# A change to a kernel

A Trainium2 kernel in Tile for eight cores. Each change is traced through the code before it is run; then its result is given, and at the end why.

## The inputs

From the reference program:

~~~python
kernel_name = 'mk_decoder_preln_d1_seqx_r8_758483'
~~~

The reference program's inputs, by name, type and shape, before any split over the cores:

~~~text
x: bfloat16 [16, 56, 128]
ctx_768: bfloat16 [16, 1500, 96]
L0_attn_W_qkv: bfloat16 [128, 384]
L0_attn_b_qkv: bfloat16 [384]
L0_attn_W_out: bfloat16 [128, 128]
L0_attn_b_out: bfloat16 [128]
L0_xattn_Wq: bfloat16 [128, 1024]
L0_xattn_Wkv: bfloat16 [96, 2048]
L0_xattn_Wproj: bfloat16 [1024, 128]
L0_xattn_bproj: bfloat16 [128]
L0_ffn_gate_w: bfloat16 [8, 128]
L0_ffn_ln_gamma: bfloat16 [128]
L0_ffn_ln_beta: bfloat16 [128]
L0_ffn_fc1s: bfloat16 [8, 512, 128]
L0_ffn_b1s: bfloat16 [8, 512]
L0_ffn_fc2s: bfloat16 [8, 128, 512]
L0_ffn_b2s: bfloat16 [8, 128]
~~~

## The kernel

This version passes the check below.

~~~python
import numpy as np
import ml_dtypes
import concourse.bass as bass
from concourse import mybir
F32 = mybir.dt.float32
BF = mybir.dt.bfloat16
FH = mybir.dt.float16
ALU = mybir.AluOpType
ACTF = mybir.ActivationFunctionType
AX = mybir.AxisListType
ENG = mybir.EngineType
EPS = 1e-5
ALL = [list(range(8))]
TIE = 2.0 ** -37
LO, HI = 1e-25, 1e18
def input_shard_spec():
    m = ("core_a", "core_b", "hbm")
    return {
        "x": (m, None, None),
        "ctx_768": (m, None, None),
        "L0_xattn_Wq": (None, m),
        "L0_xattn_Wproj": (m, None),
        "L0_ffn_fc1s": (m, None, None),
        "L0_ffn_fc2s": (m, None, None),
        "L0_ffn_b1s": (m, None),
    }
def _consts():
    p = np.arange(128)
    c = np.zeros((128, 16), np.float32)
    for j in range(4):
        c[:, j] = ((p // 8) % 4 == j)
    c[:, 4] = p < 127
    c[:, 5] = p == 127
    c[:, 6] = p % 64 < 56
    q = p % 64
    for e in range(8):
        c[:, 8 + e] = ((q < 24) & (q % 8 == e)) * 1.0 - ((q >= 32) & (q < 56) & ((q - 32) % 8 == e)) + ((q >= 56) & (q < 60))
    t = np.arange(896)
    idx = np.stack([-(t // 128) * 128 * TIE, -(t % 128) * TIE]).astype(ml_dtypes.bfloat16)
    own = np.zeros((8, 128, 128), np.float32)
    for r in range(8):
        i = 112 * r + np.where(p < 64, np.minimum(p, 55), 56 + np.minimum(p - 64, 55))
        for h in (0, 64):
            own[r, h:h + 24], own[r, h + 56:h + 58] = 1, 1
            own[r, h + 58], own[r, h + 59] = (i // 128) * 128 * TIE, (i % 128) * TIE
    own = own.astype(ml_dtypes.bfloat16)
    eo = np.zeros((128, 2, 56), np.float16)
    for b in range(2):
        for s in range(56):
            eo[64 * b + s, s % 2, 28 * b + s // 2] = 1
    return c, idx, own, eo
def kernel(tc, ins, outs):
    nc = tc.nc
    V, S, G, T, SY = nc.vector, nc.scalar, nc.gpsimd, nc.tensor, nc.sync
    out = outs[0]
    ins = {k: v[tuple(slice(None) for _ in v.shape)] for k, v in ins.items()}
    cnp, inp, onp, enp = _consts()
    ctab = nc.inline_tensor(cnp, name="ctab")
    itab = nc.inline_tensor(inp, name="itab")
    otab = nc.inline_tensor(onp, name="otab")
    etab = nc.inline_tensor(enp.reshape(128, 112), name="etab")
    with tc.sbuf_pool(name="sb", bufs=1) as sb, tc.psum_pool(name="ps", bufs=1) as ps, \
            tc.manual_schedule(engines={ENG.PE, ENG.DVE, ENG.Activation, ENG.SP, ENG.Pool}):
        def t(shape, dt, name, tag=None, bufs=None):
            return sb.tile(shape, dt, name=name, tag=tag or name, bufs=bufs or 1)
        def psS(name, shape=(128, 2, 512), dt=F32):
            return ps.tile(list(shape), dt, name=name, tag="S", bufs=2)
        def psO(i, name, shape=(128, 512), dt=F32):
            return ps.tile(list(shape), dt, name=name, tag=f"O{i}", bufs=1)
        def psM(shape, dt, name):
            return ps.tile(shape, dt, name=name, tag="M", bufs=2)
        def gather(dst, src):
            with tc.collective(replica_groups=ALL, shared_outs=[dst], sems=1) as cc:
                (rv,) = cc.sems
                cc.remote_dma_broadcast_einops(dst, src, remote_sem=rv, repeat="R p f -> S p R f")
                cc.wait_inc(rv, 16, acquire=[dst])
        xs = t([128, 128], BF, "xs")
        xflat = ins["x"].rearrange("b s d -> (b s) d")
        V.memset(xs[96:128, :], 0.0)
        wz = t([128, 512], BF, "wz")
        V.memset(wz[:], 0.0)
        def warm(dst, n, cols=512):
            for _ in range(n):
                T.matmul(dst[:, 0:cols], lhsT=wz[:, 0:128], rhs=wz[:, 0:cols], start=True, stop=True)
        SY.dma_start(xs[0:64, :], xflat[0:64])
        S.dma_start(xs[64:120, :], xflat[56:112])
        cst = t([128, 16], F32, "cst")
        SY.dma_start(cst[:], ctab[:, :])
        wqkv = t([128, 384], BF, "wqkv")
        S.dma_start(wqkv[:], ins["L0_attn_W_qkv"][:, :])
        wq2 = t([128, 128], BF, "wq2")
        SY.dma_start(wq2[:], ins["L0_xattn_Wq"][:, :])
        wp2 = t([128, 128], BF, "wp2")
        SY.dma_start(wp2[:], ins["L0_xattn_Wproj"][:, :])
        S.preload_act_table(ACTF.Exp)
        ident = t([128, 128], BF, "ident")
        V.memset(ident[:], 1.0)
        rows = t([3, 128], BF, "rows")
        rowp = t([1, 256], BF, "rowp")
        G.affine_select(out=ident[:], in_=ident[:], pattern=[[-1, 128]], compare_op=ALU.is_equal, fill=0.0, base=0, channel_multiplier=1)
        G.dma_start(rows[:], ins["L0_attn_b_qkv"].rearrange("(a b) -> a b", a=3))
        y1 = [t([125, 12, 97], BF, f"y{b}") for b in range(2)]
        G.memset(y1[0][:, :, 96:97], 1.0)
        G.memset(y1[1][:, :, 96:97], 1.0)
        P1 = t([128, 904], BF, "P1")
        G.memset(P1[:, 896:904], 1.0)
        pid = G.partition_id()
        identf = t([128, 128], F32, "identf")
        G.tensor_copy(identf[:], ident[:])
        identh = t([128, 128], FH, "identh")
        mhalf = t([128, 1], F32, "mhalf")
        V.memset(mhalf[:], -0.5)
        onesf = t([128, 128], BF, "onesf")
        G.memset(onesf[:], 1.0)
        ones1 = t([1, 128], BF, "ones1")
        V.memset(ones1[:], 1.0)
        v9 = t([128, 16, 9], FH, "v9")
        V.memset(v9[:], 0.0)
        V.memset(v9[0:56, :, 8:9], 1.0)
        V.memset(v9[64:120, :, 8:9], 1.0)
        oT = t([96, 16, 2, 64], FH, "oT")
        V.memset(oT[:, :, :, 56:64], 0.0)
        V.tensor_copy(identh[:], ident[:])
        wout = t([128, 128], BF, "wout")
        ysrc = [ins["ctx_768"][b].rearrange("(p t) c -> p t c", t=12) for b in range(2)]
        SY.dma_start(y1[0][0:112, :, 0:96], ysrc[0][0:112])
        SY.dma_start(y1[0][112:125, :, 0:96], ysrc[0][112:125])
        SY.dma_start(wout[:], ins["L0_attn_W_out"][:, :])
        f1 = t([128, 4, 128], BF, "f1")
        SY.dma_start(f1[:], ins["L0_ffn_fc1s"][0].rearrange("(c p) d -> p c d", p=128))
        f2 = t([128, 512], BF, "f2")
        SY.dma_start(f2[:], ins["L0_ffn_fc2s"][0])
        g8 = t([8, 128], BF, "g8")
        SY.dma_start(g8[:], ins["L0_ffn_gate_w"][:, :])
        rows2 = t([2, 128], BF, "rows2")
        SY.dma_start(rows2[0:1, :], ins["L0_ffn_ln_gamma"].unsqueeze(0))
        SY.dma_start(rows2[1:2, :], ins["L0_ffn_ln_beta"].unsqueeze(0))
        SY.dma_start(y1[1][0:112, :, 0:96], ysrc[1][0:112])
        SY.dma_start(y1[1][112:125, :, 0:96], ysrc[1][112:125])
        b1r = t([128, 512], BF, "b1r")
        SY.dma_start(b1r[:], ins["L0_ffn_b1s"][0].partition_broadcast(128))
        wk2 = t([96, 128], BF, "wk2")
        wv2 = t([96, 128], BF, "wv2")
        G.dma_start(wk2[:], ins["L0_xattn_Wkv"][:, bass.ds(pid * 128, 128)])
        def norm(src, tag, mid=None):
            st = t([128, 6], F32, tag + "st")
            mv = t([128, 2], F32, tag + "mv")
            ve = t([128, 1], F32, tag + "ve")
            rs = t([128, 1], F32, tag + "rs")
            V.bn_stats(st[:], src)
            V.bn_aggr(mv[:], st[:])
            V.tensor_scalar(ve[:], mv[:, 1:2], EPS, None, op0=ALU.add)
            G.tensor_tensor(rs[:], ve[:], mhalf[:], ALU.pow)
            if mid is not None:
                mid()
            xn = t([128, 128], FH, tag + "xn")
            V.tensor_scalar(xn[:], src, mv[:, 0:1], rs[:], op0=ALU.subtract, op1=ALU.mult)
            return xn
        xn = norm(xs[:], "l1")
        G.dma_start(wv2[:], ins["L0_xattn_Wkv"][:, bass.ds(pid * 128 + 1024, 128)])
        G.dma_start(rowp[:, 0:128], ins["L0_attn_b_out"].unsqueeze(0))
        G.dma_start(rowp[:, 128:256], ins["L0_xattn_bproj"].unsqueeze(0))
        w0 = psS("w0")[:, 0, :]
        warm(w0, 8)
        warm(w0, 1, 256)
        pr = psS("pr", (128, 3), BF)
        T.transpose(pr[:], rows[:], ident[0:3, 0:3])
        cols = t([128, 5], F32, "cols")
        S.copy(cols[:, 0:3], pr[:])
        cq = t([128, 1], F32, "cq")
        S.activation(cq[:], cols[:, 0:1], ACTF.Copy, scale=cst[:, 3:4])
        pt = psM([128, 128], FH, "pt1")
        T.transpose(pt[:], xn[:], identh[:])
        xnT = t([128, 128], FH, "xnT")
        V.tensor_copy(xnT[:], pt[:])
        warm(w0, 1, 256)
        pq_ = psM([128, 128], F32, "pq_")
        T.matmul(pq_[:], lhsT=wqkv[:, 0:128], rhs=xnT[:], start=True, stop=True)
        pk_ = psO(0, "pk_", (128, 128))
        T.matmul(pk_[:], lhsT=wqkv[:, 128:256], rhs=xnT[:], start=True, stop=True)
        pq2 = psO(1, "pq2", (128, 128))
        T.matmul(pq2[:], lhsT=wqkv[:, 0:128], rhs=xnT[:], start=True, stop=True)
        pv = psM([128, 128], F32, "pv")
        T.matmul(pv[:], lhsT=xnT[:], rhs=wqkv[:, 256:384], start=True, stop=True)
        qm = t([128, 3, 128], FH, "qm")
        qm3 = t([128, 128], FH, "qm3")
        kT = t([128, 128], FH, "kT")
        V.scalar_tensor_tensor(out=qm[:], in0=pq_[:].unsqueeze(1).to_broadcast([128, 3, 128]), scalar=cols[:, 0:1],
                               in1=cst[:, 0:3].unsqueeze(2).to_broadcast([128, 3, 128]), op0=ALU.add, op1=ALU.mult)
        S.activation(kT[:], pk_[:], ACTF.Identity, bias=cols[:, 1:2])
        S.activation(qm3[:], pq2[:], ACTF.Identity, scale=cst[:, 3:4], bias=cq[:])
        V.tensor_scalar(v9[:, :, 0:8], pv[:].rearrange("p (h d) -> p h d", d=8), cst[:, 6:7], None, op0=ALU.mult)
        warm(w0, 3)
        for half in range(2):
            s1 = psS(f"s1{half}")
            for g2 in range(2):
                g = half * 2 + g2
                gr = slice(32 * g, 32 * g + 32)
                for b in range(2):
                    T.matmul(s1[64 * b:64 * b + 64, g2, 0:168].rearrange("p (j q) -> p j q", j=3),
                             lhsT=kT[gr, 64 * b:64 * b + 64], rhs=qm[gr, :, 64 * b:64 * b + 56], start=True, stop=True)
                    T.matmul(s1[64 * b:64 * b + 64, g2, 168:224],
                             lhsT=kT[gr, 64 * b:64 * b + 64], rhs=qm3[gr, 64 * b:64 * b + 56], start=True, stop=True)
            S.activation(P1[:, half * 448:half * 448 + 448].rearrange("p (g c) -> p g c", g=2), s1[:, :, 0:224], ACTF.Exp)
        w1 = psO(1, "w1")
        warm(w1, 3)
        o1 = psM([128, 16, 9], F32, "o1")
        for h in range(16):
            for b in range(2):
                T.matmul(o1[64 * b:64 * b + 64, h, :], lhsT=P1[64 * b:64 * b + 64, h * 56:h * 56 + 64],
                         rhs=v9[64 * b:64 * b + 64, h, :], start=True, stop=True)
        gm = t([8, 1], F32, "gm")
        gc = t([8, 128], F32, "gc")
        gT = t([128, 8], F32, "gT")
        py0 = psS("py0", (96, 2, 8, 128), BF)
        def y0t(lo, hi):
            for k in range(lo, hi):
                T.transpose(py0[:, k // 6, k % 6, 0:125], y1[0][:, k, 0:96], ident[0:125, 0:125])
        pw = psM([128, 320], BF, "pw")
        T.transpose(pw[:, 0:128], wq2[:], ident[:])
        T.transpose(pw[:, 128:224], wk2[:], ident[0:96, 0:96])
        T.transpose(pw[:, 224:320], wv2[:], ident[0:96, 0:96])
        wT = t([128, 320], BF, "wT")
        S.copy(wT[:], pw[:])
        y0t(0, 4)
        warm(w1, 1)
        rcall = t([128, 30], F32, "rcall")
        rc1 = rcall[:, 0:16]
        V.reciprocal(rc1, o1[:, :, 8])
        on1 = t([128, 16, 8], FH, "on1")
        V.tensor_tensor(on1[:], o1[:, :, 0:8], rc1.unsqueeze(2).to_broadcast([128, 16, 8]), ALU.mult)
        pam = [psO(i, f"pam{i}") for i in range(2)]
        aw = t([128, 2, 96], FH, "aw")
        mw = t([96, 2, 128], FH, "mw")
        for i in range(2):
            r = slice(64 * i, 64 * i + 64)
            T.matmul(pam[i][:, 0:96], lhsT=wT[r, 0:128], rhs=wT[r, 128:224], start=True, stop=True)
            S.copy(aw[:, i, :], pam[i][:, 0:96])
        awa = t([128, 8, 192], FH, "awa")
        mwa = t([96, 8, 256], FH, "mwa")
        gather(awa[:], aw[:].rearrange("p a c -> p (a c)"))
        V.reduce_sum(gm[:], g8[:], axis=AX.X)
        V.tensor_scalar(gc[:], g8[:], 128.0, gm[:], op0=ALU.mult, op1=ALU.subtract)
        pa = psM([128, 128], FH, "pa")
        T.transpose(pa[:], on1[:].rearrange("p h d -> p (h d)"), identh[:])
        aT = t([128, 128], FH, "aT")
        V.tensor_scalar(aT[:], pa[:], cols[:, 2:3], float(1.0 / np.sqrt(128.0)), op0=ALU.add, op1=ALU.mult)
        y0t(4, 8)
        po = psM([128, 128], F32, "po")
        T.matmul(po[:], lhsT=ones1[:], rhs=rowp[:, 0:128], start=True, stop=False)
        T.matmul(po[:], lhsT=aT[:], rhs=wout[:], start=False, stop=True)
        x1 = t([128, 128], F32, "x1")
        V.tensor_tensor(x1[:], po[:], xs[:], ALU.add)
        y0t(8, 12)
        pgx = psM([128, 512], F32, "pgx")
        pgc = pgx[:, 0:8]
        T.transpose(pgc, gc[:], identf[0:8, 0:8])
        S.mul(gT[:], pgc, 1.0 / 128.0)
        for i in range(2):
            r = slice(64 * i, 64 * i + 64)
            T.matmul(pam[i][0:96, 128:256], lhsT=wT[r, 224:320], rhs=wp2[r, :], start=True, stop=True)
        yT = [t([97, 12, 128], BF, f"yT{b}") for b in range(2)]
        for i in range(2):
            S.copy(mw[:, i, :], pam[i][0:96, 128:256])
        S.copy(yT[0][0:96, :, 0:125].rearrange("p (a k) c -> p a k c", a=2), py0[:, :, 0:6, 0:125])
        C1 = t([128, 128], FH, "C1")
        G.affine_select(out=C1[:], in_=ident[:], pattern=[[0, 128]], compare_op=ALU.not_equal, fill=-1.0, base=-127, channel_multiplier=1)
        warm(pgx[:, 128:512], 1, 384)
        def mid():
            py = psO(0, "py10", (96, 6, 128), BF)
            for k in range(6):
                T.transpose(py[:, k, 0:125], y1[1][:, k, 0:96], ident[0:125, 0:125])
            V.tensor_copy(yT[1][0:96, 0:6, 0:125], py[:, :, 0:125])
        xn2 = norm(x1[:], "l2", mid)
        gather(mwa[:], mw[:].rearrange("p a c -> p (a c)"))
        pr2 = psM([128, 2], BF, "pr2")
        T.transpose(pr2[:], rows2[:], ident[0:2, 0:2])
        S.copy(cols[:, 3:5], pr2[:])
        LW = t([128, 128], FH, "LW")
        fT = t([128, 1024], FH, "fT")
        fraw = t([128, 512], BF, "fraw")
        fw = t([128, 8, 1024], FH, "fw")
        pf = psS("pf", (128, 2, 1024), BF)
        for c in range(4):
            T.transpose(pf[:, 0, 128 * c:128 * c + 128], f1[:, c, :], ident[:])
        for c in range(4):
            T.transpose(pf[:, 1, 128 * c:128 * c + 128], f2[:, 128 * c:128 * c + 128], ident[:])
        S.copy(fraw[:], pf[:, 0, 0:512])
        py11 = psO(1, "py11", (96, 6, 128), BF)
        for k in range(6):
            T.transpose(py11[:, k, 0:125], y1[1][:, 6 + k, 0:96], ident[0:125, 0:125])
        S.copy(yT[1][0:96, 6:12, 0:125], py11[:, :, 0:125])
        warm(pgx[:, 128:512], 1, 256)
        pt2 = psM([128, 128], FH, "pt2")
        T.transpose(pt2[:], xn2[:], identh[:])
        xn2T = t([128, 128], FH, "xn2T")
        V.tensor_copy(xn2T[:], pt2[:])
        qT = [[t([96, 448], FH, f"qT{b}{i}") for i in range(2)] for b in range(2)]
        def queries(b, i, eng):
            pq = psM([96, 448], F32, f"pq{b}{i}") if b == 0 else psO(i, f"pq{b}{i}", (96, 448))
            for k in range(8):
                h = 8 * i + k
                T.matmul(pq[:, k * 56:k * 56 + 56], lhsT=awa[:, h // 2, 96 * (h % 2):96 * (h % 2) + 96],
                         rhs=xn2T[:, 64 * b:64 * b + 56], start=True, stop=True)
            (eng.copy if eng is S else eng.tensor_copy)(qT[b][i][:], pq[:])
        queries(0, 0, V)
        queries(0, 1, S)
        V.tensor_copy(fT[:, 512:1024], pf[:, 1, 0:512])
        b2r = t([128, 1024], BF, "b2r")
        G.memset(b2r[:], 0.0)
        SY.dma_start(b2r[0:1, :], ins["L0_ffn_b2s"].rearrange("e d -> (e d)").unsqueeze(0))
        EO = t([128, 112], FH, "EO")
        SY.dma_start(EO[:], etab[:, :])
        spa = t([128, 8, 112], BF, "spa")
        G.memset(spa[:], 1.0)
        for h in (0, 64):
            SY.dma_start(spa[h + 56:h + 58].rearrange("p r f -> p (r f)"), itab[:, :])
        own = t([128, 128], BF, "own")
        G.dma_start(own[:], otab[bass.ds(pid, 1)].rearrange("r p f -> (r p) f"))
        sel = [t([128, 128], BF, f"sel{e}") for e in range(8)]
        EF = t([128, 112], F32, "EF")
        G.tensor_copy(EF[:], EO[:])
        hs = [t([128, 4, 2, 64], FH, f"hs{i}") for i in range(4)]
        for i in range(4):
            G.memset(hs[i][:, :, :, 56:64], 0.0)
        def side(i):
            if i in (0, 1):
                queries(1, i, V)
            if i == 2:
                V.tensor_scalar(LW[:], C1[:], cols[:, 3:4], None, op0=ALU.mult)
                V.tensor_copy(LW[:, 127:128], cols[:, 4:5])
            if i == 5:
                pf3 = psM([128, 512], F32, "pf3")
                T.matmul(pf3[:], lhsT=LW[:], rhs=fraw[:], start=True, stop=True)
                V.scalar_tensor_tensor(out=fT[:, 0:512], in0=b1r[:], scalar=cst[:, 5:6], in1=pf3[:], op0=ALU.mult, op1=ALU.add)
                gather(fw[:], fT[:])
        on1b = t([128, 3, 96], FH, "on1b")
        on = [t([128, 7, 96], FH, f"on{b}") for b in range(2)]
        rc = [[rcall[:, 16 + 7 * b + 4 * i:20 + 7 * b + 3 * i] for i in range(2)] for b in range(2)]
        oo = {}
        Ps = {}
        def smm(b, k):
            s2 = psS(f"s2{b}_{k}")
            for i in range(2):
                T.matmul(s2[0:125, i, 0:448], lhsT=yT[b][0:96, k, 0:125], rhs=qT[b][i][:], start=True, stop=True)
            P = t([125, 896], BF, f"P{b}_{k}", tag="P", bufs=5)
            S.activation(P[:].rearrange("p (a c) -> p a c", a=2), s2[0:125, :, 0:448], ACTF.Exp, scale=0.125)
            Ps[b, k] = P
        def pvmm(b, k):
            if k == 0:
                oo[b] = [psO(i, f"oo{b}{i}") if b == 0 else psM([128, 512], F32, f"oo{b}{i}") for i in range(2)]
            P = Ps.pop((b, k))
            for j in range(7):
                bank, col = (0, j) if j < 4 else (1, j - 4)
                T.matmul(oo[b][bank][:, col * 97:col * 97 + 97], lhsT=P[:, 128 * j:128 * j + 128], rhs=y1[b][:, k, :],
                         start=(k == 0 and j in (0, 4)), stop=(k == 11), skip_group_check=True)
        def normalize(b):
            for i, lo, n in ((0, 0, 4), (1, 4, 3)):
                o3 = oo[b][i][:, 0:97 * n].rearrange("p (j c) -> p j c", c=97)
                V.reciprocal(rc[b][i], o3[:, :, 96])
                V.tensor_tensor(on[b][:, lo:lo + n, :], o3[:, :, 0:96], rc[b][i].unsqueeze(2).to_broadcast([128, n, 96]), ALU.mult)
        pend = []
        for i in range(24):
            b, k = divmod(i, 12)
            smm(b, k)
            pend.append((b, k))
            lag = 2
            while len(pend) > lag:
                pvmm(*pend.pop(0))
                if pend[0] == (1, 0):
                    normalize(0)
            side(i)
            if i == 16:
                tc.mark_branch_hint_location("guard", hint=0, engines=[ENG.PE])
        pot0 = psO(0, "pot0", (96, 896), FH)
        for j in range(7):
            T.transpose(pot0[:, 128 * j:128 * j + 128], on[0][:, j, :], identh[:])
        V.tensor_copy(oT[:, :, 0, 0:56], pot0[:].rearrange("p (h s) -> p h s", s=56))
        for bk in pend:
            pvmm(*bk)
        w2 = psS("w2")[:, 0, :]
        warm(w2, 1)
        o3 = [oo[1][i][:, 0:97 * n].rearrange("p (j c) -> p j c", c=97) for i, n in ((0, 4), (1, 3))]
        for i in range(2):
            V.reciprocal(rc[1][i], o3[i][:, :, 96])
        for j in range(3):
            S.activation(on1b[:, j, :], o3[1][:, j, 0:96], ACTF.Copy, scale=rc[1][1][:, j:j + 1])
        V.tensor_tensor(on[1][:, 0:4, :], o3[0][:, :, 0:96], rc[1][0].unsqueeze(2).to_broadcast([128, 4, 96]), ALU.mult)
        ck = t([128, 30], F32, "ck")
        cnt = t([128, 1], F32, "cnt")
        flag = t([1, 1], mybir.dt.int32, "flag")
        V.tensor_scalar(ck[:], rcall[:], LO, HI, op0=ALU.max, op1=ALU.min)
        V.scalar_tensor_tensor(out=ck[:], in0=ck[:], scalar=1.0, in1=rcall[:], op0=ALU.mult, op1=ALU.is_equal, accum_out=cnt[:])
        pota = psO(1, "pota", (96, 512), FH)
        for j in range(4):
            T.transpose(pota[:, 128 * j:128 * j + 128], on[1][:, j, :], identh[:])
        V.tensor_copy(oT[:, 0:9, 1, 0:56], pota[:, 0:504].rearrange("p (h s) -> p h s", s=56))
        potb = psS("potb", (96, 512), FH)
        for j in range(3, 7):
            T.transpose(potb[:, 128 * j - 384:128 * j - 256], on[1][:, 3, :] if j == 3 else on1b[:, j - 4, :], identh[:])
        S.copy(oT[:, 9:16, 1, 0:56], potb[:, 120:512].rearrange("p (h s) -> p h s", s=56))
        S.preload_act_table(ACTF.Gelu_apprx_tanh)
        pfl = psM([1, 1], F32, "pfl")
        T.matmul(pfl[:], lhsT=cnt[:], rhs=mhalf[:], start=True, stop=True)
        V.tensor_scalar(flag[:], pfl[:], 1924.0, 2.0, op0=ALU.add, op1=ALU.mult)
        px = psM([128, 128], F32, "px")
        x2 = t([128, 128], F32, "x2")
        T.matmul(px[:], lhsT=ones1[:], rhs=rowp[:, 128:256], start=True, stop=False)
        for h in range(16):
            T.matmul(px[:], lhsT=oT[:, h].rearrange("p b s -> p (b s)"), rhs=mwa[:, h // 2, 128 * (h % 2):128 * (h % 2) + 128], start=False, stop=(h == 15))
        bad = nc.values_load(flag[0:1, 0:1], min_val=0, max_val=7680)
        def stable():
            for b in range(2):
                G.memset(yT[b][96:97], 1.0)
            sc = t([128, 16, 56], F32, "sc")
            mx = t([128, 16], F32, "mx")
            Pq = t([128, 16, 64], BF, "Pq")
            V.memset(Pq[:, :, 56:64], 0.0)
            for half in range(2):
                ss = psS(f"ss{half}")
                for g2 in range(2):
                    g = half * 2 + g2
                    gr = slice(32 * g, 32 * g + 32)
                    for j in range(4):
                        for b in range(2):
                            q = qm[gr, j, 64 * b:64 * b + 64] if j < 3 else qm3[gr, 64 * b:64 * b + 64]
                            T.matmul(ss[64 * b:64 * b + 64, g2, 56 * j:56 * j + 56], lhsT=q, rhs=kT[gr, 64 * b:64 * b + 56], start=True, stop=True)
                h8 = slice(8 * half, 8 * half + 8)
                for g2 in range(2):
                    h4 = slice(8 * half + 4 * g2, 8 * half + 4 * g2 + 4)
                    sv = ss[:, g2, 0:224].rearrange("p (j k) -> p j k", j=4)
                    V.tensor_reduce(mx[:, h4], sv, axis=AX.X, op=ALU.max)
                    V.tensor_tensor(sc[:, h4], sv, mx[:, h4].unsqueeze(2).to_broadcast([128, 4, 56]), ALU.subtract)
                S.activation(Pq[:, h8, 0:56], sc[:, h8], ACTF.Exp)
            vb = []
            for b in range(2):
                pvb = psO(b, f"pvb{b}")
                v_ = t([128, 16, 9], FH, f"vb{b}")
                for h2 in range(2):
                    T.matmul(pvb[64 * h2:64 * h2 + 64, 0:128], lhsT=xnT[:, 64 * b:64 * b + 64], rhs=wqkv[:, 256:384], start=True, stop=True)
                V.tensor_scalar(v_[:, :, 0:8], pvb[:, 0:128].rearrange("p (h d) -> p h d", d=8), cst[:, 6:7], None, op0=ALU.mult)
                V.tensor_copy(v_[:, :, 8:9], cst[:, 6:7].unsqueeze(1).to_broadcast([128, 16, 1]))
                vb.append(v_)
            os_ = [psO(h2, f"os{h2}") for h2 in range(2)]
            rs_ = t([128, 8, 2], F32, "rs_")
            ons = t([128, 8, 2, 8], FH, "ons")
            Pt = t([128, 128], BF, "Pt")
            Pqv = Pq[:].rearrange("p h k -> p (h k)")
            vf = t([128, 2, 18], FH, "vf")
            onr = t([128, 8, 18], F32, "onr")
            with tc.For_i(0, 8) as hp:
                pp = psS("pp", (128, 2, 1024), BF)
                T.transpose(pp[:, 0, 0:128], Pqv[:, bass.ds(hp * 128, 128)], ident[:])
                V.tensor_copy(Pt[:], pp[:, 0, 0:128])
                for b in range(2):
                    V.tensor_copy(vf[:, b, :], vb[b][:].rearrange("p h d -> p (h d)")[:, bass.ds(hp * 18, 18)])
                for h2 in range(2):
                    hr = slice(64 * h2, 64 * h2 + 64)
                    for b in range(2):
                        T.matmul(os_[h2][64 * b:64 * b + 64, 0:9], lhsT=Pt[hr, 64 * b:64 * b + 64], rhs=vf[hr, b, 9 * h2:9 * h2 + 9], start=True, stop=True)
                    V.tensor_copy(onr[:, bass.ds(hp, 1), 9 * h2:9 * h2 + 9], os_[h2][:, 0:9].unsqueeze(1))
            for h2 in range(2):
                ov_ = onr[:, :, 9 * h2:9 * h2 + 9]
                V.reciprocal(rs_[:, :, h2], ov_[:, :, 8])
                V.tensor_tensor(ons[:, :, h2, :], ov_[:, :, 0:8], rs_[:, :, h2].unsqueeze(2).to_broadcast([128, 8, 8]), ALU.mult)
            pas = psM([128, 128], FH, "pas")
            T.transpose(pas[:], ons[:].rearrange("p a h d -> p (a h d)"), identh[:])
            aTs = t([128, 128], FH, "aTs")
            V.tensor_scalar(aTs[:], pas[:], cols[:, 2:3], float(1.0 / np.sqrt(128.0)), op0=ALU.add, op1=ALU.mult)
            pos = psM([128, 128], F32, "pos")
            T.matmul(pos[:], lhsT=ones1[:], rhs=rowp[:, 0:128], start=True, stop=False)
            T.matmul(pos[:], lhsT=aTs[:], rhs=wout[:], start=False, stop=True)
            V.tensor_tensor(x1[:], pos[:], xs[:], ALU.add)
            xns = norm(x1[:], "l2s")
            pts = psM([128, 128], FH, "pts")
            T.transpose(pts[:], xns[:], identh[:])
            V.tensor_copy(xn2T[:], pts[:])
            qF = [t([97, 896], FH, f"qF{b}") for b in range(2)]
            onS = t([128, 7, 96], FH, "onS")
            rcs = t([128, 7], F32, "rcs")
            mm = t([128, 2], F32, "mm")
            nm = t([128, 1], FH, "nm")
            Pf = t([125, 896], BF, "Pf")
            with tc.For_i(0, 8) as c:
                pqs = psO(0, "pqs", (96, 2, 128))
                for i in range(2):
                    T.matmul(pqs[:, i, :], lhsT=awa[:, bass.ds(c, 1), 96 * i:96 * i + 96].rearrange("p a c -> p (a c)"), rhs=xn2T[:], start=True, stop=True)
                for b in range(2):
                    V.tensor_copy(qF[b][0:96, bass.ds(c * 112, 112)].rearrange("p (a s) -> p a s", a=2), pqs[:, :, 64 * b:64 * b + 56])
            for b in range(2):
                pm = psM([1, 896], FH, f"pm{b}")
                with tc.For_i(0, 7) as j:
                    sa = psS(f"sa{b}")
                    sb_ = psS(f"sb{b}")
                    for k3 in range(3):
                        dst = sa[:, k3, 0:500] if k3 < 2 else sb_[:, 0, 0:500]
                        T.matmul(dst.rearrange("p (a c) -> p a c", a=4), lhsT=qF[b][0:96, bass.ds(j * 128, 128)],
                                 rhs=yT[b][0:96, 4 * k3:4 * k3 + 4, 0:125], start=True, stop=True)
                    V.tensor_reduce(mm[:, 0:1], sa[:, :, 0:500], axis=AX.XY, op=ALU.max)
                    V.tensor_reduce(mm[:, 1:2], sb_[:, 0, 0:500], axis=AX.X, op=ALU.max)
                    V.tensor_scalar(nm[:], mm[:, 0:1], mm[:, 1:2], -1.0, op0=ALU.max, op1=ALU.mult)
                    T.transpose(pm[0:1, bass.ds(j * 128, 128)], nm[:], identh[:])
                V.tensor_copy(qF[b][96:97, :], pm[:])
                of = [psO(i, f"of{b}{i}") for i in range(2)]
                for i in range(2):
                    T.matmul(of[i][:, 0:388], lhsT=wz[:, 0:128], rhs=wz[:, 0:388], start=True, stop=False, skip_group_check=True)
                with tc.For_i(0, 12) as k:
                    sx = psS(f"sx{b}")
                    for i in range(2):
                        T.matmul(sx[0:125, i, 0:448], lhsT=yT[b][:, bass.ds(k, 1), 0:125].rearrange("p a c -> p (a c)"), rhs=qF[b][:, 448 * i:448 * i + 448], start=True, stop=True)
                    S.activation(Pf[:].rearrange("p (a c) -> p a c", a=2), sx[0:125, :, 0:448], ACTF.Exp, scale=0.125)
                    for j in range(7):
                        bank, col = (0, j) if j < 4 else (1, j - 4)
                        T.matmul(of[bank][:, col * 97:col * 97 + 97], lhsT=Pf[:, 128 * j:128 * j + 128], rhs=y1[b][:, bass.ds(k, 1), :].rearrange("p a c -> p (a c)"),
                                 start=False, stop=False, skip_group_check=True)
                for i, lo, n in ((0, 0, 4), (1, 4, 3)):
                    o4 = of[i][:, 0:97 * n].rearrange("p (j c) -> p j c", c=97)
                    V.reciprocal(rcs[:, lo:lo + n], o4[:, :, 96])
                    V.tensor_tensor(onS[:, lo:lo + n, :], o4[:, :, 0:96], rcs[:, lo:lo + n].unsqueeze(2).to_broadcast([128, n, 96]), ALU.mult)
                pot = psM([96, 896], FH, f"pots{b}")
                with tc.For_i(0, 7) as j:
                    T.transpose(pot[:, bass.ds(j * 128, 128)], onS[:, bass.ds(j, 1), :].rearrange("p a c -> p (a c)"), identh[:])
                V.tensor_copy(oT[:, :, b, 0:56], pot[:].rearrange("p (h s) -> p h s", s=56))
            T.matmul(px[:], lhsT=ones1[:], rhs=rowp[:, 128:256], start=True, stop=False, skip_group_check=True)
            oTv = oT[:].rearrange("p h b s -> p (h b s)")
            with tc.For_i(0, 8) as c:
                for i in range(2):
                    T.matmul(px[:], lhsT=oTv[:, bass.ds(c * 256 + 128 * i, 128)], rhs=mwa[:, bass.ds(c, 1), 128 * i:128 * i + 128].rearrange("p a c -> p (a c)"),
                             start=False, stop=False, skip_group_check=True)
            S.preload_act_table(ACTF.Gelu_apprx_tanh)
        with tc.If(bad != 0, preferred_fallthrough_block=True, label="guard"):
            stable()
        V.tensor_tensor(x2[:], px[:], x1[:], ALU.add)
        pxt = psM([128, 128], F32, "pxt")
        T.transpose(pxt[:], x2[:], identf[:])
        w4 = psS("w4")[:, 0, :]
        warm(w4, 2)
        x2T = t([128, 128], F32, "x2T")
        S.copy(x2T[:], pxt[:])
        st3 = t([128, 6], F32, "st3")
        mv3 = t([128, 2], F32, "mv3")
        V.bn_stats(st3[:], x2[:])
        V.bn_aggr(mv3[:], st3[:])
        ve3 = t([128, 2], F32, "ve3")
        V.tensor_scalar(ve3[:, 0:1], mv3[:, 1:2], EPS, None, op0=ALU.add)
        V.tensor_scalar(ve3[:, 1:2], mv3[:, 1:2], 1.0 + EPS, EPS * EPS, op0=ALU.mult, op1=ALU.add)
        rs3 = t([128, 2], F32, "rs3")
        G.tensor_tensor(rs3[:], ve3[:], mhalf[:].to_broadcast([128, 2]), ALU.pow)
        pg = psS("pg", (128, 8))
        T.matmul(pg[:], lhsT=x2T[:], rhs=gT[:], start=True, stop=True)
        oe = [psO(i, f"oe{i}") for i in range(2)]
        for i in range(2):
            T.matmul(oe[i][:], lhsT=onesf[:], rhs=b2r[:, 512 * i:512 * i + 512], start=True, stop=False, skip_group_check=True)
        v3 = t([128, 3, 8], F32, "v3")
        th = t([128, 8], F32, "th")
        S.activation(th[:], pg[:], ACTF.Tanh, scale=rs3[:, 0:1])
        z = t([128, 128], FH, "z")
        V.tensor_scalar(z[:], x2[:], mv3[:, 0:1], rs3[:, 1:2], op0=ALU.subtract, op1=ALU.mult)
        u = t([128, 128], F32, "u")
        xu = t([128, 128], F32, "xu")
        pz = psM([128, 128], FH, "pz")
        T.transpose(pz[:], z[:], identh[:])
        zT = t([128, 128], FH, "zT")
        S.activation(zT[:], pz[:], ACTF.Identity, scale=cst[:, 4:5], bias=cst[:, 5:6])
        V.tensor_scalar(v3[:, 0, :], th[:], 1.0, 0.5, op0=ALU.add, op1=ALU.mult)
        vb = v3[:].rearrange("p a e -> p (a e)").bitcast(BF).rearrange("p (n two) -> p n two", two=2)[:, :, 1]
        V.tensor_tensor(v3[:, 1, :], v3[:, 0, :], vb[:, 0:8], ALU.subtract)
        V.tensor_tensor(v3[:, 2, :], v3[:, 1, :], vb[:, 8:16], ALU.subtract)
        warm(w4, 1)
        V.tensor_scalar(u[:], x2[:], mv3[:, 0:1], rs3[:, 0:1], op0=ALU.subtract, op1=ALU.mult)
        psp = psM([128, 128], BF, "psp")
        for h in (0, 32, 96):
            T.transpose(psp[h:h + 24, :], vb, ident[:])
        warm(w4, 1)
        spT = t([24, 112], BF, "spT")
        V.tensor_copy(spT[:].rearrange("p (b s) -> p b s", b=2), psp[0:24, :].rearrange("p (b s) -> p b s", b=2)[:, :, 0:56])
        gather(spa[0:24], spT[:])
        for h in (32, 96):
            V.tensor_copy(own[h:h + 24, :], psp[h:h + 24, :])
        for e in range(4):
            V.tensor_scalar(sel[e][:], own[:], cst[:, 8 + e:9 + e], None, op0=ALU.mult)
        V.tensor_copy(spa[64:88], spa[0:24])
        V.tensor_tensor(xu[:], x2[:], u[:], ALU.add)
        Ev = t([128, 4, 112], FH, "Ev")
        for e in range(4, 8):
            G.tensor_scalar(sel[e][:], own[:], cst[:, 8 + e:9 + e], None, op0=ALU.mult)
        for e in range(4):
            G.tensor_scalar(Ev[:, e, :], EO[:], v3[:, 0, 4 + e:5 + e], None, op0=ALU.mult)
        oes = [t([128, 4, 128], FH, f"oes{i}") for i in range(2)]
        zv = zT[:].rearrange("p (b s) -> p b s", b=2)[:, :, 0:56]
        def fc1(e):
            ph = psS(f"ph{e}")[:, 0, 0:448] if e < 2 else psM([128, 448], F32, f"ph{e}")[:]
            for c in range(4):
                T.matmul(ph[:, 112 * c:112 * c + 112].rearrange("p (b s) -> p b s", b=2),
                         lhsT=fw[:, e, 128 * c:128 * c + 128], rhs=zv, start=True, stop=True)
            S.activation(hs[e % 4][:, :, :, 0:56], ph.rearrange("p (c b s) -> p c b s", b=2, s=56), ACTF.Gelu_apprx_tanh)
        def fc2(e):
            for c in range(4):
                T.matmul(oe[e // 4][:, (e % 4) * 128:(e % 4) * 128 + 128], lhsT=hs[e % 4][:, c].rearrange("p b s -> p (b s)"),
                         rhs=fw[:, e, 512 + 128 * c:640 + 128 * c], start=False, stop=(c == 3), skip_group_check=True)
        dw = [t([128, 112], FH, f"dw{e}") for e in range(8)]
        acts = (5, 7)
        rank = [t([128, 2], F32, f"rank{e}") for e in range(8)]
        dds = {}
        def dmm(e):
            if e in acts:
                dds[e] = [psM([128, 448], F32, f"dd{e}{i}") for i in range(2)]
                ap = [d[:] for d in dds[e]]
            else:
                dds[e] = psS(f"dd{e}")
                ap = [dds[e][:, i, 0:448] for i in range(2)]
            for i in range(2):
                r = slice(64 * i, 64 * i + 64)
                T.matmul(ap[i], lhsT=sel[e][r], rhs=spa[r, 4 * i:4 * i + 4, :], start=True, stop=True)
        def rk(e):
            dd = dds.pop(e)
            if e in acts:
                for i in range(2):
                    jk = t([128, 448], BF, f"jk{e}{i}", tag="jka", bufs=1)
                    S.activation(jk[:], dd[i][:], ACTF.Sign, accum_out=rank[e][:, i:i + 1])
            else:
                jk = t([128, 2, 448], BF, f"jk{e}", tag="jkv", bufs=2)
                V.tensor_scalar(jk[:], dd[:, :, 0:448], 0.0, None, op0=ALU.is_gt, op1=ALU.add, accum_out=rank[e][:, 0:1])
        def weigh(e):
            thr = 111.5
            if e in acts:
                th_ = t([128, 1], F32, f"thr{e}")
                V.tensor_scalar(th_[:], rank[e][:, 1:2], -1.0, -672.0, op0=ALU.mult, op1=ALU.add)
                thr = th_[:]
            if e < 4:
                w = t([128, 1], F32, f"w{e}")
                V.scalar_tensor_tensor(out=w[:], in0=rank[e][:, 0:1], scalar=thr, in1=v3[:, 0, e:e + 1], op0=ALU.is_lt, op1=ALU.mult)
                G.tensor_scalar(dw[e][:], EO[:], w[:], None, op0=ALU.mult)
            else:
                V.scalar_tensor_tensor(out=dw[e][:], in0=rank[e][:, 0:1].to_broadcast([128, 112]), scalar=thr,
                                       in1=Ev[:, e - 4, :], op0=ALU.is_lt, op1=ALU.mult)
        def comb(e, stop=False):
            for i in range(2):
                T.matmul(res[i][:], lhsT=dw[e][:, 56 * i:56 * i + 56], rhs=oes[e // 4][:, e % 4, :], start=False, stop=stop, skip_group_check=True)
        for e in range(4):
            fc1(e)
        fc2(0)
        dmm(0)
        rk(0)
        fc2(1)
        dmm(1)
        rk(1)
        fc1(4)
        fc2(2)
        fc1(5)
        fc2(3)
        weigh(0)
        dmm(2)
        rk(2)
        S.copy(oes[0][:], oe[0][:].rearrange("p (e d) -> p e d", e=4))
        fc1(6)
        fc2(4)
        weigh(1)
        dmm(3)
        rk(3)
        fc1(7)
        fc2(5)
        weigh(2)
        dmm(4)
        rk(4)
        fc2(6)
        dmm(5)
        rk(5)
        fc2(7)
        weigh(3)
        dmm(6)
        rk(6)
        S.copy(oes[1][:], oe[1][:].rearrange("p (e d) -> p e d", e=4))
        dmm(7)
        rk(7)
        weigh(4)
        res = [psO(i, f"res{i}", (56, 128)) for i in range(2)]
        for i in range(2):
            T.matmul(res[i][:], lhsT=EF[:, 56 * i:56 * i + 56], rhs=xu[:], start=True, stop=False, skip_group_check=True)
        for e in range(5):
            comb(e)
        weigh(5)
        comb(5)
        weigh(6)
        comb(6)
        weigh(7)
        comb(7, True)
        ro = t([56, 256], BF, "ro")
        V.tensor_copy(ro[:, 0:128], res[0][:])
        S.copy(ro[:, 128:256], res[1][:])
        every = t([56, 8, 256], BF, "every")
        gather(every[:], ro[:])
        ov = out.rearrange("(r b) s e -> r (b s e)", r=8).rearrange("r (p f) -> p r f", f=256)
        SY.dma_start(ov, every[:])
~~~

## The check

Each version is built for the chip and then run in the instruction-level simulator with its race detector on. The run must end, and the outputs must be finite and agree with the reference within bounds. A version can fail by a data race, a semaphore race, a deadlock, NaN or inf, wrong values, a read of memory that it has not written, or a refusal by the build. The simulator fills memory that was never written with NaN and refuses most reads of bytes that still belong to an earlier tile. Tile gives a tile its slot at its first write; tiles of one tag take their slots in the order in which the code first writes them, while other ready work may be reordered; a deadlock over slots is found when the kernel is built.

## Change 1, to the kernel above

~~~diff
--- before.py
+++ after.py
@@ -422,15 +422,13 @@
                     g = half * 2 + g2
                     gr = slice(32 * g, 32 * g + 32)
                     for j in range(4):
-                        for b in range(2):
-                            q = qm[gr, j, 64 * b:64 * b + 64] if j < 3 else qm3[gr, 64 * b:64 * b + 64]
-                            T.matmul(ss[64 * b:64 * b + 64, g2, 56 * j:56 * j + 56], lhsT=q, rhs=kT[gr, 64 * b:64 * b + 56], start=True, stop=True)
+                        T.matmul(ss[:, g2, 128 * j:128 * j + 128], lhsT=qm[gr, j, :] if j < 3 else qm3[gr, :], rhs=kT[gr, :], start=True, stop=True)
                 h8 = slice(8 * half, 8 * half + 8)
-                for g2 in range(2):
-                    h4 = slice(8 * half + 4 * g2, 8 * half + 4 * g2 + 4)
-                    sv = ss[:, g2, 0:224].rearrange("p (j k) -> p j k", j=4)
-                    V.tensor_reduce(mx[:, h4], sv, axis=AX.X, op=ALU.max)
-                    V.tensor_tensor(sc[:, h4], sv, mx[:, h4].unsqueeze(2).to_broadcast([128, 4, 56]), ALU.subtract)
+                for b in range(2):
+                    tr = slice(64 * b, 64 * b + 64)
+                    sv = ss[tr].rearrange("p g (j k) -> p (g j) k", j=4)[:, :, 64 * b:64 * b + 56]
+                    V.tensor_reduce(mx[tr, h8], sv, axis=AX.X, op=ALU.max)
+                    V.tensor_tensor(sc[tr, h8], sv, mx[tr, h8].unsqueeze(2).to_broadcast([64, 8, 56]), ALU.subtract)
                 S.activation(Pq[:, h8, 0:56], sc[:, h8], ACTF.Exp)
             vb = []
             for b in range(2):
@@ -480,16 +478,16 @@
             rcs = t([128, 7], F32, "rcs")
             mm = t([128, 2], F32, "mm")
             nm = t([128, 1], FH, "nm")
-            Pf = t([125, 896], BF, "Pf")
+            Pf = [t([125, 896], BF, f"Pf{b}") for b in range(2)]
             with tc.For_i(0, 8) as c:
                 pqs = psO(0, "pqs", (96, 2, 128))
                 for i in range(2):
                     T.matmul(pqs[:, i, :], lhsT=awa[:, bass.ds(c, 1), 96 * i:96 * i + 96].rearrange("p a c -> p (a c)"), rhs=xn2T[:], start=True, stop=True)
                 for b in range(2):
                     V.tensor_copy(qF[b][0:96, bass.ds(c * 112, 112)].rearrange("p (a s) -> p a s", a=2), pqs[:, :, 64 * b:64 * b + 56])
-            for b in range(2):
-                pm = psM([1, 896], FH, f"pm{b}")
-                with tc.For_i(0, 7) as j:
+            pm = [psM([1, 896], FH, f"pm{b}") for b in range(2)]
+            with tc.For_i(0, 7) as j:
+                for b in range(2):
                     sa = psS(f"sa{b}")
                     sb_ = psS(f"sb{b}")
                     for k3 in range(3):
@@ -499,28 +497,32 @@
                     V.tensor_reduce(mm[:, 0:1], sa[:, :, 0:500], axis=AX.XY, op=ALU.max)
                     V.tensor_reduce(mm[:, 1:2], sb_[:, 0, 0:500], axis=AX.X, op=ALU.max)
                     V.tensor_scalar(nm[:], mm[:, 0:1], mm[:, 1:2], -1.0, op0=ALU.max, op1=ALU.mult)
-                    T.transpose(pm[0:1, bass.ds(j * 128, 128)], nm[:], identh[:])
-                V.tensor_copy(qF[b][96:97, :], pm[:])
-                of = [psO(i, f"of{b}{i}") for i in range(2)]
+                    T.transpose(pm[b][0:1, bass.ds(j * 128, 128)], nm[:], identh[:])
+            for b in range(2):
+                V.tensor_copy(qF[b][96:97, :], pm[b][:])
+            of = [[psO(i, f"of0{i}") if b == 0 else psM([128, 512], F32, f"of1{i}") for i in range(2)] for b in range(2)]
+            for b in range(2):
                 for i in range(2):
-                    T.matmul(of[i][:, 0:388], lhsT=wz[:, 0:128], rhs=wz[:, 0:388], start=True, stop=False, skip_group_check=True)
-                with tc.For_i(0, 12) as k:
+                    T.matmul(of[b][i][:, 0:388], lhsT=wz[:, 0:128], rhs=wz[:, 0:388], start=True, stop=False, skip_group_check=True)
+            with tc.For_i(0, 12) as k:
+                for b in range(2):
                     sx = psS(f"sx{b}")
                     for i in range(2):
                         T.matmul(sx[0:125, i, 0:448], lhsT=yT[b][:, bass.ds(k, 1), 0:125].rearrange("p a c -> p (a c)"), rhs=qF[b][:, 448 * i:448 * i + 448], start=True, stop=True)
-                    S.activation(Pf[:].rearrange("p (a c) -> p a c", a=2), sx[0:125, :, 0:448], ACTF.Exp, scale=0.125)
+                    S.activation(Pf[b][:].rearrange("p (a c) -> p a c", a=2), sx[0:125, :, 0:448], ACTF.Exp, scale=0.125)
                     for j in range(7):
                         bank, col = (0, j) if j < 4 else (1, j - 4)
-                        T.matmul(of[bank][:, col * 97:col * 97 + 97], lhsT=Pf[:, 128 * j:128 * j + 128], rhs=y1[b][:, bass.ds(k, 1), :].rearrange("p a c -> p (a c)"),
+                        T.matmul(of[b][bank][:, col * 97:col * 97 + 97], lhsT=Pf[b][:, 128 * j:128 * j + 128], rhs=y1[b][:, bass.ds(k, 1), :].rearrange("p a c -> p (a c)"),
                                  start=False, stop=False, skip_group_check=True)
+            for b in range(2):
                 for i, lo, n in ((0, 0, 4), (1, 4, 3)):
-                    o4 = of[i][:, 0:97 * n].rearrange("p (j c) -> p j c", c=97)
+                    o4 = of[b][i][:, 0:97 * n].rearrange("p (j c) -> p j c", c=97)
                     V.reciprocal(rcs[:, lo:lo + n], o4[:, :, 96])
                     V.tensor_tensor(onS[:, lo:lo + n, :], o4[:, :, 0:96], rcs[:, lo:lo + n].unsqueeze(2).to_broadcast([128, n, 96]), ALU.mult)
-                pot = psM([96, 896], FH, f"pots{b}")
-                with tc.For_i(0, 7) as j:
-                    T.transpose(pot[:, bass.ds(j * 128, 128)], onS[:, bass.ds(j, 1), :].rearrange("p a c -> p (a c)"), identh[:])
-                V.tensor_copy(oT[:, :, b, 0:56], pot[:].rearrange("p (h s) -> p h s", s=56))
+                pot = psS(f"pots{b}", (96, 2048), FH)
+                for j in range(7):
+                    T.transpose(pot[:, j * 128:j * 128 + 128], onS[:, j, :], identh[:])
+                V.tensor_copy(oT[:, :, b, 0:56], pot[:, 0:896].rearrange("p (h s) -> p h s", s=56))
             T.matmul(px[:], lhsT=ones1[:], rhs=rowp[:, 128:256], start=True, stop=False, skip_group_check=True)
             oTv = oT[:].rearrange("p h b s -> p (h b s)")
             with tc.For_i(0, 8) as c:
~~~

### Trace

Step 1. The hunks in order.
- Score hunk: in `stable()`, one 128x128 matmul per (g2, j) into `ss[:, g2, 128 * j:128 * j + 128]` (tag S) replaces two batch matmuls. The reduce and subtract run per batch on partitions `tr` over `sv`, a strided view of `ss`.
- `Pf` becomes two SBUF tiles of 1792 bytes per partition.
- Max pass: `pm` becomes a list of two `psM([1, 896], FH, ...)` tiles. Loop j goes outside loop b, and the transposes write `pm[b]`. The copies to `qF[b][96:97, :]` move behind the loop.
- Accumulator pass: `of` becomes 2x2, with `of0*` on tags O0 and O1 and `of1*` from `psM`. Loop k goes outside loop b.
- Output pass: `o4` reads `of[b][i]`. `pot` moves from tag M to tag S with shape (96, 2048) FH, and its seven transposes are unrolled.

Step 2. Is the new score matmul legal in shape and bank? `ss` is (128, 2, 512) F32, so each g2 is one 2 KiB bank. For j = 0 the output is columns 0:128; for j = 3 it is 384:512, ending exactly at the bank edge. lhsT is `qm[gr, j, :]`, 32 rows by 128 columns, and rhs is `kT[gr, :]`, 32 by 128. Both start at partition 32*g. All 128 columns of `qm`, `qm3` and `kT` were written by full-width instructions from `pq_`, `pq2` and `pk_`. Every group uses `start=True, stop=True` with nothing accumulated later, so clearing the bank's bits does no harm. This closes.

Step 3. Does the view pick the right keys? `ss[tr].rearrange("p g (j k) -> p (g j) k", j=4)` merges g (step 512) with j (step 128, count 4), which is one uniform step of 128. The slice `64 * b:64 * b + 56` gives batch 1 keys 64..119, matching the token layout of `xs`. Merged index 5 with half = 1 is g2 = 1, j = 1, head 8 + 5 = 13, and `h8` puts it at 13. Shapes are [64, 8, 56] against `mx[tr, h8]` as [64, 8]. The subtract has one PSUM input and one SBUF input, which meets the Trainium skill's PSUM rule of at most one PSUM tensor input for a VectorE instruction. Rows 56..63 and 120..127 of `sc` are written too. No fault here.

Step 4. `Pf[b]`: the activation writes all 125x896 of it before the seven matmuls read it on each trip. Growth is 1792 bytes per partition. The total is not formed, since the growth is small.

Step 5. How many M slots are free inside `stable()`? `psM` is `tag="M", bufs=2`. Before the If the code writes `pfl`, which `V.tensor_scalar(flag[:], pfl[:], ...)` reads, so it can be released. Then it writes `px`: `T.matmul(px[:], lhsT=ones1[:], rhs=rowp[:, 128:256], start=True, stop=False)` and sixteen more matmuls. `px` is written again near the end of `stable()` and read after the If by `V.tensor_tensor(x2[:], px[:], x1[:], ALU.add)`. So `px` holds one of the two slots for the whole of `stable()`, and one slot remains.

Step 6. Did the old body live on one slot? The order there was `pas`, `pos`, `pts`, `pm0`, `pots0`, `pm1`, `pots1`. Each one's last reader comes before the next one's first write: `aTs` reads `pas`, the add reads `pos`, the copy to `xn2T` reads `pts`, the copy to `qF[0][96:97]` reads `pm0`. One free slot is enough for that chain, so the two-buffer count and the earlier code agree.

Step 7. Run the new max loop.
- Trip j = 0, b = 0: `sa0` takes an S slot and `sb0` the other. After the reduces, `T.transpose(pm[0][0:1, ...0:128], nm[:], identh[:])` is the first write of `pm0`. It takes the one free M slot, which `pts` has left. Holders are now `px` and `pm0`.
- Trip j = 0, b = 1: `sa1` and `sb1` reuse the S slots of `sa0` and `sb0`, whose readers come before. Then the transpose into `pm[1]` is the first write of `pm1` and needs a third M slot.

Which release could supply it? `pm0` is still written on trips j = 1 to 6, and its last reader is `V.tensor_copy(qF[b][96:97, :], pm[b][:])`, which now stands behind the whole loop. `px` is released only after the add behind the If. Trip 0 cannot finish without a slot, the loop cannot end without trip 0, and the copy that frees `pm0` waits for the loop's end.

Step 8. Can reordering break this cycle? Pulling the copy of `pm0` forward is barred by its data: columns 896 - 128 = 768 to 895 are written only on trip j = 6. Pulling `x2`'s add forward is barred because `px` is rewritten inside `stable()` and read outside the conditional. The M tag cannot borrow either: S is 2 x 2 banks, O0 and O1 one each, M two, which together are 8 banks, all that the Trainium skill's PSUM page gives a partition. Neither the loop nor the scheduler offers a way out. The cycle stands.

Step 9. Could the branch not being taken at run time hide it? `with tc.If(bad != 0, ...)` decides at run time, but `stable()` is traced and its tiles get slots whenever the kernel is built. The check states that a slot deadlock is found when the kernel is built, so a `bad` of 0 does not help.

Step 10. The accumulator pass has the same count. `of[1][0]` and `of[1][1]` are both `psM`, first written by the zero matmuls with `wz`, and both live through all twelve trips of k until `o4` reads them. With `px` that is three M tiles on two slots. The first write of `of11` would wait for `of10`, whose readers come after the loop. This is a second cycle, independent of the first.

Step 11. `pot` on tag S: (96, 2048) FH is 4096 bytes, equal to the S slot size. The seven transposes cover columns 0:896, 1792 bytes, inside the first bank, and the copy reads `pot[:, 0:896]`, all of it written. `sx0` and `sx1` have been read by then. `onS` is reused for b = 1 after the b = 0 transposes read it, and `rcs` after the b = 0 `V.tensor_tensor` reads it, which Tile's dependencies order. Nothing wrong in this place.

Step 12. The interleaved loops share `mm` and `nm` between the batches. Each is rewritten only after its reader, an order Tile tracks, so values would be right if the slots existed.

Step 13. Weighing. The score hunk, `Pf` and `pot` close. The deciding fault is the M tag: `px`, `pm0` and `pm1` must be alive together on two slots, with `px`, `of10` and `of11` a second instance. It is certain on every schedule and comes before any simulated value. The forecast is that the build will report a deadlock over PSUM slots, met first at the first write of `pm1`.

Verdict before the run: it deadlocks (chance of passing: 3 in 100).

### Result

The version deadlocked.

~~~text
concourse.bass_interp.DeadlockException: Deadlock detected!
Tile pm0_977 (needed by I-979, BassTileLoopBlock from kernel.py::489) is waiting for a slot of tag 'M' of pool 'ps' (bufs=2); only 1 of that tag's slots is held (by px_817), but this control-flow block can't start until as many are free as its body uses.
If the tiles on a line above must be live at the same time, raise bufs= for their tag or give some of them another tag.
Core 0, ins I-1009, InstTensorCopy from kernel.py::502 deadlocked waiting for instruction I-999, InstMatmult from kernel.py::500 to complete in instruction I-1009
Core 0, ins I-1009, InstTensorCopy from kernel.py::502 deadlocked waiting for instruction I-979, BassTileLoopBlock from kernel.py::489 to start in instruction I-1009
Core 0, ins I-1010, InstTensorCopy from kernel.py::502 deadlocked waiting for instruction I-1008, InstMatmult from kernel.py::500 to complete in instruction I-1010
Core 0, ins I-1010, InstTensorCopy from kernel.py::502 deadlocked waiting for instruction I-1009, InstTensorCopy from kernel.py::502 to start in instruction I-1010
Core 0, ins I-1015, InstMatmult from kernel.py::506 deadlocked waiting for instruction I-979, BassTileLoopBlock from kernel.py::489 to start in instruction I-1015
Core 0, ins I-1016, InstMatmult from kernel.py::506 deadlocked waiting for instruction I-1015, InstMatmult from kernel.py::506 to start in instruction I-1016
Core 0, ins I-1017, InstMatmult from kernel.py::506 deadlocked waiting for instruction I-1008, InstMatmult from kernel.py::500 to start in instruction I-1017
Core 0, ins I-1017, InstMatmult from kernel.py::506 deadlocked waiting for instruction I-1016, InstMatmult from kernel.py::506 to start in instruction I-1017
Core 0, ins I-1018, InstMatmult from kernel.py::506 deadlocked waiting for instruction I-1017, I
~~~

## Trying a fix

Step 7 found it: `pm0_977` is the tile waiting in loop block I-979, tag 'M' has bufs=2, and `px_817` holds one slot, while the body uses both `pm0` and `pm1`. Step 10 names the same slip in `of10` and `of11`, mended here too.

~~~diff
--- before.py
+++ after.py
@@ -486,5 +486,5 @@
                 for b in range(2):
                     V.tensor_copy(qF[b][0:96, bass.ds(c * 112, 112)].rearrange("p (a s) -> p a s", a=2), pqs[:, :, 64 * b:64 * b + 56])
-            pm = [psM([1, 896], FH, f"pm{b}") for b in range(2)]
+            pm = [psO(b, f"pm{b}", (1, 896), FH) for b in range(2)]
             with tc.For_i(0, 7) as j:
                 for b in range(2):
@@ -501,8 +501,7 @@
             for b in range(2):
                 V.tensor_copy(qF[b][96:97, :], pm[b][:])
-            of = [[psO(i, f"of0{i}") if b == 0 else psM([128, 512], F32, f"of1{i}") for i in range(2)] for b in range(2)]
-            for b in range(2):
-                for i in range(2):
-                    T.matmul(of[b][i][:, 0:388], lhsT=wz[:, 0:128], rhs=wz[:, 0:388], start=True, stop=False, skip_group_check=True)
+            of = [psO(i, f"of{i}") if i < 2 else psM([128, 512], F32, "of2") for i in range(3)]
+            for i in range(3):
+                T.matmul(of[i][:, 0:485], lhsT=wz[:, 0:128], rhs=wz[:, 0:485], start=True, stop=False, skip_group_check=True)
             with tc.For_i(0, 12) as k:
                 for b in range(2):
@@ -512,10 +511,10 @@
                     S.activation(Pf[b][:].rearrange("p (a c) -> p a c", a=2), sx[0:125, :, 0:448], ACTF.Exp, scale=0.125)
                     for j in range(7):
-                        bank, col = (0, j) if j < 4 else (1, j - 4)
-                        T.matmul(of[b][bank][:, col * 97:col * 97 + 97], lhsT=Pf[b][:, 128 * j:128 * j + 128], rhs=y1[b][:, bass.ds(k, 1), :].rearrange("p a c -> p (a c)"),
+                        bank, col = divmod(7 * b + j, 5)
+                        T.matmul(of[bank][:, col * 97:col * 97 + 97], lhsT=Pf[b][:, 128 * j:128 * j + 128], rhs=y1[b][:, bass.ds(k, 1), :].rearrange("p a c -> p (a c)"),
                                  start=False, stop=False, skip_group_check=True)
             for b in range(2):
-                for i, lo, n in ((0, 0, 4), (1, 4, 3)):
-                    o4 = of[b][i][:, 0:97 * n].rearrange("p (j c) -> p j c", c=97)
+                for i, lo, n, c0 in (((0, 0, 5, 0), (1, 5, 2, 0)), ((1, 0, 3, 2), (2, 3, 4, 0)))[b]:
+                    o4 = of[i][:, 97 * c0:97 * (c0 + n)].rearrange("p (j c) -> p j c", c=97)
                     V.reciprocal(rcs[:, lo:lo + n], o4[:, :, 96])
                     V.tensor_tensor(onS[:, lo:lo + n, :], o4[:, :, 0:96], rcs[:, lo:lo + n].unsqueeze(2).to_broadcast([128, n, 96]), ALU.mult)
~~~

`pm0` and `pm1` take O0 and O1, idle between `pqs` and the accumulators. Fourteen blocks of 97 columns pack 5, 5 and 4 into O0, O1 and one M slot, at most 485 of 512 columns, so M holds only `px` and `of2`, and both S slots stay for `sx0` and `sx1`. The new risk is the middle bank shared by the batches: its bits are set once and nothing restarts it. A hidden fault, such as SBUF space for the second `Pf`, remains possible. Chance of passing: 87 in 100.

The patched version passed the check.

The pass confirms that the slots suffice and the build ends. No hunk was run alone, so the need for the 5, 5 and 4 packing is not proven, and no printed line shows that the If's arm ran. It was not run on a chip. The patch cures the fault and keeps both merged loops. It gives up separate accumulator banks per batch, and zeroing `of[0]` and `of[1]` must wait for the copies of `pm`.

## Why change 1 failed

A tile first written in a loop body and read only behind the loop keeps its slot through the loop, and a control-flow block whose tiles hold no slot of a tag yet starts only when as many of that tag's slots are free as its body uses. The second half comes from the message. Before the change each batch had its own loop, and the copy to `qF[b][96:97, :]` behind it freed the slot for `pots0`, and the copy to `oT` freed it again before `pm1`.

On a chip. The build stops while the instructions are being ordered, so no program exists and nothing reaches a chip.

The trace in hindsight. The forecast was right, by the right count: steps 5 and 7 decided it, three M tiles on two slots. Step 7 is false in its mechanism: "Holders are now `px` and `pm0`" and "Trip 0 cannot finish without a slot". The loop block never starts, so `pm0`, `sa0` and `sb0` hold nothing and trip 0 is not entered. Step 13's "met first at the first write of `pm1`" is false likewise: the named tile is `pm0`. The shortage in step 10 follows from the code, but no run reached it; the patched version lacks it, since M holds only `px` and `of2` there. The result leaves steps 2, 3 and 11 untested in the failing version; the patched version keeps those lines and passed the check, but they stand under the If, and nothing printed shows that its arm ran.

To carry over. When two loops over batches are merged into one, count per tag the most tiles first written in the new body that must be live at once, those still read behind it included, add the tiles held from outside, and compare with `bufs`: more than `bufs` deadlocks the build, and a control-flow block whose tiles hold no slot of the tag yet also needs as many slots free as its body uses before it starts.
